# A change to a kernel

A Trainium2 kernel in raw Bass. Each change is traced through the code before it is run; then its result is given, and at the end why.

## The inputs

From the reference program:

~~~python
kernel_name = 'mk_seq_preln_d1_jaxref_r4_864439'
_drawn_inputs = setup_inputs
def setup_inputs(seed: int=0):
    np.random.seed(seed)
    _w = jnp.asarray
    def _L0_attn_setup():
        import jax, jax.numpy as jnp
        import numpy as np
        EPS = 1e-08
        def elu_feature_map(x):
            return jax.nn.elu(x) + 1.0
        key = jax.random.key(seed)
        ks = jax.random.split(key, 5)
        B, S, D = (2, 1024, 256)
        scale = 1.0 / np.sqrt(D).astype(np.float32)
        x = jax.random.normal(ks[0], (B, S, D), dtype=jnp.float32)
        Wq = jax.random.normal(ks[1], (D, D), dtype=jnp.float32) * scale
        Wk = jax.random.normal(ks[2], (D, D), dtype=jnp.float32) * scale
        Wv = jax.random.normal(ks[3], (D, D), dtype=jnp.float32) * scale
        Wo = jax.random.normal(ks[4], (D, D), dtype=jnp.float32) * scale
        return {'x': x, 'Wq': Wq, 'Wk': Wk, 'Wv': Wv, 'Wo': Wo}
    _L0_attn_in = _L0_attn_setup()
    def _L0_ffn_setup():
        import jax, jax.numpy as jnp
        import numpy as np
        E, H, I = (8, 256, 128)
        NG, TKG, TOPK = (4, 2, 4)
        SCALE = 2.5
        def _mlp(x, wg, wu, wd):
            return jax.nn.silu(x @ wg) * (x @ wu) @ wd
        key = jax.random.key(seed)
        ks = jax.random.split(key, 8)
        s = 0.02
        return {'hidden_states': jax.random.normal(ks[0], (32, 64, H), jnp.float32), 'gate_w': jax.random.normal(ks[1], (E, H), jnp.float32) * np.float32(np.sqrt(2.0 / H)), 'correction_bias': jnp.zeros((E,), jnp.float32), 'Wg': jax.random.normal(ks[2], (E, H, I), jnp.float32) * s, 'Wu': jax.random.normal(ks[3], (E, H, I), jnp.float32) * s, 'Wd': jax.random.normal(ks[4], (E, I, H), jnp.float32) * s, 'Wg_s': jax.random.normal(ks[5], (H, I), jnp.float32) * s, 'Wu_s': jax.random.normal(ks[6], (H, I), jnp.float32) * s, 'Wd_s': jax.random.normal(ks[7], (I, H), jnp.float32) * s}
    _L0_ffn_in = _L0_ffn_setup()
    _d = {'L0_attn_x': _L0_attn_in['x'], 'L0_attn_Wq': _L0_attn_in['Wq'], 'L0_attn_Wk': _L0_attn_in['Wk'], 'L0_attn_Wv': _L0_attn_in['Wv'], 'L0_attn_Wo': _L0_attn_in['Wo'], 'L0_ffn_gate_w': _L0_ffn_in['gate_w'], 'L0_ffn_correction_bias': _L0_ffn_in['correction_bias'], 'L0_ffn_Wg': _L0_ffn_in['Wg'], 'L0_ffn_Wu': _L0_ffn_in['Wu'], 'L0_ffn_Wd': _L0_ffn_in['Wd'], 'L0_ffn_Wg_s': _L0_ffn_in['Wg_s'], 'L0_ffn_Wu_s': _L0_ffn_in['Wu_s'], 'L0_ffn_Wd_s': _L0_ffn_in['Wd_s']}
    _x0 = _d['L0_attn_x']
    _d['L0_attn_x'] = jax.random.normal(jax.random.fold_in(jax.random.key(seed), 1), (16, 512, 256), dtype=_x0.dtype)
    del _x0
    return _d
def setup_inputs(seed=0):
    import zlib
    import numpy as np
    out = dict(_drawn_inputs(seed))
    spreads = {'L0_ffn_correction_bias': (0.0, 0.8)}
    factors = {'L0_attn_Wq': 4.311,
     'L0_ffn_gate_w': 4.889,
     'L0_ffn_Wg': 3.602,
     'L0_ffn_Wu': 3.56,
     'L0_ffn_Wd': 3.563,
     'L0_ffn_Wg_s': 4.876,
     'L0_ffn_Wu_s': 4.775,
     'L0_ffn_Wd_s': 4.799}
    for name, (base, spread) in spreads.items():
        noise = np.random.default_rng([zlib.crc32(name.encode()), seed]).standard_normal(out[name].shape)
        drawn = base * np.exp(spread * noise) if base else spread * noise
        out[name] = jnp.asarray(drawn.astype(out[name].dtype))
    for name, factor in factors.items():
        out[name] = (out[name] * factor).astype(out[name].dtype)
    return out
~~~

## The kernel

This version passes the check below. Parts that the changes do not touch are left out, as marked.

~~~python
import concourse.bass as bass
from concourse import mybir
from contextlib import ExitStack
import numpy as np
B, S, D = 16, 512, 256
H, DH = 16, 16
E, FF = 8, 128
GROUPS, TOP_GROUPS, TOP_K = 4, 2, 4
ROUTE_SCALE = 2.5
LN_EPS, ATT_EPS, ROUTE_EPS = 1e-5, 1e-8, 1e-20
P = 128
SUBS = S // P
KC = D // P
MH = P // DH
PAIRS = H // 2
PER_G = E // GROUPS
SLOTS = E + 1
ET, HR, CW, SM, GB = 3, 3, 4, 8, 3
SCHEDULE = (
    [("gate", 0), ("up", 0), ("turn", 0), ("turn", 1), ("split", 0), ("gate", 1), ("weights_turn", 0),
     ("k", 0), ("q", 0), ("up", 1), ("k", 1), ("q", 1), ("k_split", 0), ("q_split", 0),
     ("down", 0), ("v", 0), ("v", 1), ("split", 1), ("k_split", 1), ("q_split", 1), ("gate", 2),
# ... lines 23 to 34 left out
EXPERT_PARTS = ("gate", "up", "split", "down", "weights_turn", "result")
FIRST_NORM = [("ln1_stats", 0), ("ln1_apply", 0)]
ATTENTION = [x for x in SCHEDULE if x[0] not in EXPERT_PARTS]
EXPERTS = [x for x in SCHEDULE if x[0] in EXPERT_PARTS]
BANKED = ("turn", "v", "k", "q", "k_turn", "state", "scores", "den_turn", "spread", "wo")
def fills(part):
    name, i = part
    return [(name, 2 * i), (name, 2 * i + 1)] if name == "scores" else [part]
USE = {u: n for n, u in enumerate(u for x in SCHEDULE if x[0] in BANKED for u in fills(x))}
USES = len(USE)
assert USES % 2 == 0
def linear_attention_moe(nc, x, w_qkvo, w_gate_up, w_down, w_router, bias, consts, out):
    f32, f32r = mybir.dt.float32, mybir.dt.float32r
    ALU, ACT, AX = mybir.AluOpType, mybir.ActivationFunctionType, mybir.AxisListType
    ctx = ExitStack()
    with ctx:
        def sb(name, shape, dt=f32):
            return ctx.enter_context(nc.sbuf_tensor(name, shape, dt))
        def ps(name, shape):
            return ctx.enter_context(nc.psum_tensor(name, shape, f32))
        def sem(name):
            return ctx.enter_context(nc.semaphore(name))
        wa_hi, wa_lo = (sb(f"wa_{n}", [P, KC, 4 * D], f32r) for n in ("hi", "lo"))
        wg_hi, wg_lo = (sb(f"wg_{n}", [P, SLOTS, 2, KC, FF], f32r) for n in ("hi", "lo"))
        wd_hi, wd_lo = (sb(f"wd_{n}", [P, SLOTS, D], f32r) for n in ("hi", "lo"))
        wr_parts = sb("wr_parts", [P, KC, 2, E], f32r)
        wr_raw = sb("wr_raw", [P, KC, E])
# ... lines 62 to 73 left out
        at_hi, at_lo = (sb(f"at_{n}", [P, KC, S], f32r) for n in ("hi", "lo"))
        num_t = sb("num_t", [P, KC, S])
        norm2 = num_t[:, :, :].rearrange("p k (a d) -> p (k a) d", d=D)
        xt_hi, xt_lo = ([sb(f"xt_{n}{i}", [P, KC, S], f32r) for i in range(2)] for n in ("hi", "lo"))
        kf, qf = sb("kf", [P, KC, S]), sb("qf", [P, KC, S])
        expo = sb("expo", [P, 2, S])
        k_hi, k_lo = (sb(f"k_{n}", [P, KC, S], f32r) for n in ("hi", "lo"))
        q_hi, q_lo = (sb(f"q_{n}", [P, KC, 2, S], f32r) for n in ("hi", "lo"))
# ... lines 82 to 92 left out
        def compared(at, n):
            c, q = at + SUBS * n * 2 * n, SUBS * n * n
            return (spare[:, at:c].rearrange("p (s a t b) -> p s a t b", s=SUBS, a=n, t=2),
                    spare[:, c:c + q].rearrange("p (s a b) -> p s a b", s=SUBS, a=n))
# ... lines 97 to 111 left out
        stage = cw_all[:, :, :].rearrange("p (a s) n -> p a (s n)", a=2)
        et = sb("et", [P, ET, S])
        h_hi, h_lo = (sb(f"h_{n}", [P, HR, S], f32r) for n in ("hi", "lo"))
        bank = [ps(f"bank{i}", [P, S]) for i in range(2)]
# ... lines 116 to 118 left out
        cw_dram = nc.dram_tensor("cw_dram", [2, E, S], f32, kind="Internal").ap()
# ... lines 120 to 123 left out
        split_hi = sem("split_hi")
        split_lo = sem("split_lo")
        zeros_set = sem("zeros_set")
        x_loaded = sem("x_loaded")
        filled = sem("filled")
        drained = [sem(f"drained{i}") for i in range(2)]
# ... lines 130 to 151 left out
        cw_used = sem("cw_used")
        g_filled = sem("g_filled")
        g_drained = sem("g_drained")
# ... lines 155 to 159 left out
        chain_a, chain_e = sem("chain_a"), sem("chain_e")
        def wait(eng, s, value):
            if isinstance(value, int) and value <= 0:
                return
            eng.wait_ge(s, value)
        def wait_filled(eng, b, part):
            eng.wait_ge(filled, USES * b + USE[part] + 1)
        def wait_drained(eng, b, *parts, fill=None):
            need = [0, 0]
            for part in parts:
                n = USE[part]
                need[n % 2] = max(need[n % 2], n // 2 + 1)
            new = [USE[u] for u in fills(fill)] if fill else []
            for n in new:
                need[n % 2] = max(need[n % 2], n // 2)
            for j in range(2):
                if need[j] or j in [n % 2 for n in new]:
                    wait(eng, drained[j], USES // 2 * b + need[j])
        def bank_of(part):
            return bank[USE[part] % 2]
        def run(step, eng):
            step(FIRST_NORM, -2, -1, 0)
            step(ATTENTION, -1, -1, 1)
            step(SCHEDULE, 0, 0, 0)
            with eng.Fori(0, (B - 2) // 2) as k:
                step(SCHEDULE, k * 2 + 1, k, 1)
                step(SCHEDULE, k * 2 + 2, k + 1, 0)
            step(EXPERTS, B - 1, (B - 1) // 2, 1)
        PIECES = []
        for kc in range(KC):
            PIECES.append((w_qkvo[:, kc], 4 * D, wa_hi[:, kc], wa_lo[:, kc]))
        GU = 2 * KC * FF
# ... lines 192 to 199 left out
                           wd_hi[:, s:s + n].rearrange("p s n -> p (s n)"),
                           wd_lo[:, s:s + n].rearrange("p s n -> p (s n)")))
        NP = len(PIECES)
        SPLIT_EVERY = 4
        def piece_after(parts, t):
            n = KC + t // SPLIT_EVERY
            return n if parts is ATTENTION and t % SPLIT_EVERY == 0 and n <= NP else None
        block = ctx.enter_context(nc.Block())
        @block.sync
        def _(sp):
            def load_x(b):
                sp.dma_start(x_in[:, :, :], x_v[b] if isinstance(b, int) else
                             x_v[bass.ds(b, 1)].rearrange("a p s d -> p (a s) d")).then_inc(x_loaded, 16)
            load_x(0)
            sp.dma_start(cst[:, :], consts).then_inc(small_in, 16)
            sp.dma_start(bias_sb[:, :], bias.partition_broadcast(P)).then_inc(small_in, 16)
            sp.dma_start(wr_raw[:, :, :], w_router).then_inc(small_in, 16)
            for n, (src, cols, _, _) in enumerate(PIECES):
                if n >= 2:
                    sp.wait_ge(split_lo, n - 1)
                sp.dma_start(stage[:, n % 2, 0:cols], src).then_inc(staged[n % 2], 16)
            def step(parts, b, half, parity):
                a, pa = b + 1, 1 - parity
                for name, i in parts:
                    if name == "down" and i < E - CW:
                        load_cw(b, parity, i + CW)
                    elif name == "ln2_stats":
                        wait_drained(sp, a, ("wo", 1))
                        next_x(a)
                    elif name == "weights_turn":
                        sp.wait_ge(cwt_ready, b + 1)
                        sp.dma_start(cw_dram[parity].rearrange("e (s p) -> (e s) p", p=P), cw_t[:, :])\
                            .then_inc(cw_stored, 16)
                        if isinstance(b, int) and b == 0:
                            sp.wait_ge(split_lo, NP)
                        for e in range(CW):
                            load_cw(b, parity, e)
                    elif name == "result":
                        sp.wait_ge(y_drained, 2 * b + 2)
                        sp.dma_start(out_v[b] if isinstance(b, int) else
                                     out_v[bass.ds(b, 1)].rearrange("a p s d -> p (a s) d"),
                                     x_mid[parity][:, :, :]).then_inc(out_sent[parity], 16)
            def next_x(a):
                load_x((a + 1) % B)
            def load_cw(b, parity, e):
                if e == 0:
                    sp.wait_ge(cw_stored, 16 * b + 16)
                wait(sp, cw_used, E * b + e - CW + 1)
                sp.dma_start(cw_all[:, e % CW, :], cw_dram[parity, e].partition_broadcast(P))\
                    .then_inc(cw_loaded[e % CW], 16)
            run(step, sp)
            sp.wait_ge(out_sent[0], 16 * (B // 2))
            sp.wait_ge(out_sent[1], 16 * (B // 2))
            sp.wait_ge(x_loaded, 16 * (B + 1))
        @block.scalar
        def _(act):
            def weights_high(n):
                if n < NP:
                    _, cols, hi, _ = PIECES[n]
                    act.wait_ge(staged[n % 2], 16 * (n // 2 + 1))
                    nc.scalar.activation(hi, stage[:, n % 2, 0:cols], ACT.Copy).then_inc(split_hi, 1)
                else:
                    nc.scalar.activation(wr_parts[:, :, 0, :], wr_raw[:, :, :], ACT.Copy).then_inc(split_hi, 1)
            act.wait_ge(small_in, 48)
            for n in range(KC):
                weights_high(n)
            def step(parts, b, half, parity):
                a, pa = b + 1, 1 - parity
                def h_high(e):
                    if e == 0:
                        act.wait_ge(g_drained, 2 * SLOTS * b + 2)
                    else:
                        act.wait_ge(cw_used, E * b + e)
                    wait(act, down_done, SLOTS * b + e - HR + 1)
                    nc.scalar.activation(h_hi[:, e % HR, :], et[:, e % ET, :], ACT.Copy)\
                        .then_inc(h_hi_done, 1)
                for t, (name, i) in enumerate(parts):
                    part = (name, i)
                    if piece_after(parts, t) is not None:
                        weights_high(piece_after(parts, t))
                    if name == "gate":
                        act.wait_ge(g_filled, 2 * SLOTS * b + 2 * i + 1)
                        wait(act, h_lo_done, SLOTS * b + i - ET + 1)
                        nc.scalar.activation(et[:, i % ET, :], g_bank[2 * i % GB][:, :], ACT.Tanh,
                                             scale=0.5).then_inc(tanh_done, 1)
                    elif name == "split":
                        h_high(i)
                    elif name == "turn":
                        wait_filled(act, a, part)
                        dst = at_hi if i < 2 else xt_hi[pa]
                        nc.scalar.activation(dst[:, i % 2, :], bank_of(part)[:, :], ACT.Copy)\
                            .then_inc(turn_hi, 1)
                    elif name == "v":
                        if i == 0:
                            act.wait_ge(zeros_set, 1)
                        wait_filled(act, a, part)
                        nc.scalar.activation(v_win[:, 2 * i:2 * i + 2, :, 0:3:2, :]
                                             .rearrange("p s g t d -> p (s g) t d"),
                                             bank_of(part)[:, :].rearrange("p (g t d) -> p g t d", t=2, d=DH),
                                             ACT.Copy).then_inc(drained[USE[part] % 2], 1)
                    elif name in ("k", "q"):
                        n = 2 * i + (name == "q")
                        wait_filled(act, a, part)
                        if i > 0:
                            wait_drained(act, a, (name, i - 1))
                        nc.scalar.activation(expo[:, n % 2, :], bank_of(part)[:, :], ACT.Relu, scale=-1.0)\
                            .then_inc(relu_done, 1)
                        act.wait_ge(relu_done, 4 * a + n + 1)
                        nc.scalar.activation(expo[:, n % 2, :], expo[:, n % 2, :], ACT.Exp, scale=-1.0)\
                            .then_inc(exp_done, 1)
                    elif name == "k_split":
                        wait_drained(act, a, ("k", i))
                        nc.scalar.activation(k_hi[:, i, :], kf[:, i, :], ACT.Copy).then_inc(k_hi_done, 1)
                    elif name == "q_split":
                        wait_drained(act, a, ("q", i))
                        for j in range(2):
                            nc.scalar.activation(q_hi[:, i, j, :], qf[:, i, :], ACT.Copy,
                                                 scale=cst[:, C_EO + j:C_EO + j + 1]).then_inc(q_hi_done, 1)
                    elif name == "k_turn":
                        wait_filled(act, a, part)
                        nc.scalar.activation(k_tok[:, i, :, :].rearrange("p c d -> p (c d)"),
                                             bank_of(part)[:, 0:(SUBS - 1) * P], ACT.Copy)\
                            .then_inc(drained[USE[part] % 2], 1)
                    elif name == "den_turn":
                        act.wait_ge(rden_done, 2 * a + i + 1)
                        nc.scalar.activation(expo[:, i, :].rearrange("p (a d) -> p a d", d=DH),
                                             rden[:, i, :, :].rearrange("p s h -> p (s h)").unsqueeze(2)
                                             .broadcast_to([P, S // DH, DH]), ACT.Copy).then_inc(rden_wide, 1)
                    elif name == "inter" and i % 2 == 1:
                        act.wait_ge(o_filled, 2 * a + i // 2 + 1)
                        nc.scalar.activation(num_t[:, i // 2, :], o_bank[:, :], ACT.Copy).then_inc(num_done, 1)
                    elif name == "spread":
                        wait_drained(act, a, part)
                        nc.scalar.activation(at_hi[:, i, :], num_t[:, i, :], ACT.Copy).then_inc(att_hi_done, 1)
                    elif name == "route":
# ... lines 335 to 337 left out
                    elif name == "weights_turn":
                        act.wait_ge(cwt_filled, b + 1)
                        wait(act, cw_stored, 16 * b)
                        nc.scalar.activation(cw_t[:, :], o_bank[0:E * SUBS, 0:P], ACT.Copy)\
                            .then_inc(cwt_ready, 1)
            run(step, act)
        @block.gpsimd
        def _(pool):
            nc.gpsimd.memset(v_win[:, :, :, 1, :], 0.0).then_inc(zeros_set, 1)
            pool.wait_ge(small_in, 48)
            def step(parts, b, half, parity):
                a = b + 1
                def weigh(e):
                    if e == 0:
                        return
                    r = (e - 1) % CW
                    pool.wait_ge(cw_loaded[r], 16 * (E // CW * b + (e - 1) // CW + 1))
                    pool.wait_ge(g_drained, 2 * SLOTS * b + 2 * e + 2)
                    nc.gpsimd.tensor_tensor(et[:, e % ET, :], et[:, e % ET, :], cw_all[:, r, :], ALU.mult)\
                        .then_inc(cw_used, 1)
                def h_low(e):
                    pool.wait_ge(h_hi_done, SLOTS * b + e + 1)
                    nc.gpsimd.tensor_tensor(h_lo[:, e % HR, :], et[:, e % ET, :],
                                            h_hi[:, e % HR, :].bitcast(f32), ALU.subtract)\
                        .then_inc(h_lo_done, 1)
                for name, i in parts:
                    if name == "up":
                        weigh(i)
                    elif name == "split":
                        h_low(i)
                    elif name == "cum":
                        pool.wait_ge(cum_done, 2 * a + i + 1)
                        nc.gpsimd.tensor_tensor(expo[:, i, :], expo[:, i, :], qf[:, i, :], ALU.mult)\
                            .then_inc(qk_done, 1)
                    elif name in ("ln1_apply", "ln2_apply"):
                        pool.wait_ge(var_ready, 2 * a + (3 if name == "ln1_apply" else 2))
                        nc.gpsimd.tensor_tensor(rstd[:, :], veps[:, :], power, ALU.pow)\
                            .then_inc(rstd_ready, 1)
            run(step, pool)
        @block.vector
        def _(dve):
            dve.wait_ge(small_in, 48)
            def weights_low(n):
                dve.wait_ge(split_hi, n + 1)
                if n < NP:
                    _, cols, hi, lo = PIECES[n]
                    nc.vector.tensor_tensor(lo, stage[:, n % 2, 0:cols], hi.bitcast(f32), ALU.subtract)\
                        .then_inc(split_lo, 1)
                else:
                    nc.vector.tensor_tensor(wr_parts[:, :, 1, :], wr_raw[:, :, :],
                                            wr_parts[:, :, 0, :].bitcast(f32), ALU.subtract).then_inc(split_lo, 1)
            def step(parts, b, half, parity):
                a, pa = b + 1, 1 - parity
                own = [0 if parts is FIRST_NORM else CHAIN_A * a + CHAIN_NORM]
                def link(ins):
                    own[0] += 1
                    ins.then_inc(chain_a, 1)
                    dve.wait_ge(chain_a, own[0])
# ... lines 396 to 410 left out
                def layernorm_apply(src, norm, n):
                    dve.wait_ge(rstd_ready, n)
                    for s in range(SUBS):
                        last = nc.vector.tensor_scalar(norm[:, s, :], src[:, s, :], mean[:, s:s + 1],
                                                       rstd[:, s:s + 1], ALU.subtract, ALU.mult)
                    last.then_inc(norm_ready, 1)
                def beaten(values, n, cmp, eq, before, rank):
                    other = values.unsqueeze(2).broadcast_to([P, SUBS, n, n])
                    own_v = values.unsqueeze(3).broadcast_to([P, SUBS, n, n])
                    nc.vector.tensor_tensor(cmp[:, :, :, 0, :], other, own_v, ALU.is_gt)
                    link(nc.vector.tensor_tensor(eq[:, :, :, :], other, own_v, ALU.is_equal))
                    link(nc.vector.tensor_tensor(cmp[:, :, :, 1, :], eq[:, :, :, :],
                                                 before.unsqueeze(1).broadcast_to([P, SUBS, n, n]),
                                                 ALU.mult))
                    link(nc.vector.tensor_reduce(rank[:, :, :],
                                                 cmp[:, :, :, :, :].rearrange("p s a t b -> p (s a) (t b)"),
                                                 AX.X, ALU.add))
                if parts is ATTENTION:
                    for n in range(KC):
                        weights_low(n)
                for t, (name, i) in enumerate(parts):
                    part = (name, i)
                    if piece_after(parts, t) is not None:
                        weights_low(piece_after(parts, t))
                    if name == "gate":
                        dve.wait_ge(tanh_done, SLOTS * b + i + 1)
                        nc.vector.scalar_tensor_tensor(et[:, i % ET, :], et[:, i % ET, :], 1.0,
                                                       g_bank[2 * i % GB][:, :], ALU.add, ALU.mult)\
                            .then_inc(g_drained, 1)
                    elif name == "up":
                        dve.wait_ge(g_filled, 2 * SLOTS * b + 2 * i + 2)
                        dve.wait_ge(g_drained, 2 * SLOTS * b + 2 * i + 1)
                        nc.vector.scalar_tensor_tensor(et[:, i % ET, :], et[:, i % ET, :], 0.5,
                                                       g_bank[(2 * i + 1) % GB][:, :], ALU.mult, ALU.mult)\
                            .then_inc(g_drained, 1)
                    elif name == "result":
                        dve.wait_ge(down_done, SLOTS * b + SLOTS)
                        for j in range(2):
                            xm = x_mid[parity][:, 2 * j:2 * j + 2, :]
# ... lines 450 to 461 left out
                    elif name == "turn":
                        dve.wait_ge(turn_hi, 4 * a + i + 1)
                        dst, hi = (at_lo, at_hi) if i < 2 else (xt_lo[pa], xt_hi[pa])
                        nc.vector.tensor_tensor(dst[:, i % 2, :], bank_of(part)[:, :],
                                                hi[:, i % 2, :].bitcast(f32), ALU.subtract)\
                            .then_inc(drained[USE[part] % 2], 1)
                    elif name in ("k", "q"):
                        n = 2 * i + (name == "q")
                        dve.wait_ge(exp_done, 4 * a + n + 1)
                        dst = kf if name == "k" else qf
                        nc.vector.scalar_tensor_tensor(dst[:, i, :], bank_of(part)[:, :], 0.0,
                                                       expo[:, n % 2, :], ALU.max, ALU.add)\
                            .then_inc(drained[USE[part] % 2], 1)
                    elif name == "k_split":
                        dve.wait_ge(k_hi_done, 2 * a + i + 1)
                        nc.vector.tensor_tensor(k_lo[:, i, :], kf[:, i, :], k_hi[:, i, :].bitcast(f32),
                                                ALU.subtract).then_inc(k_lo_done, 1)
                    elif name == "q_split":
                        for j in range(2):
                            dve.wait_ge(q_hi_done, 4 * a + 2 * i + j + 1)
                            nc.vector.scalar_tensor_tensor(q_lo[:, i, j, :], qf[:, i, :],
                                                           cst[:, C_EO + j:C_EO + j + 1],
                                                           q_hi[:, i, j, :].bitcast(f32),
                                                           ALU.mult, ALU.subtract).then_inc(q_lo_done, 1)
                    elif name == "state":
                        wait_filled(dve, a, part)
                        nc.vector.tensor_tensor(st[:, :, :],
                                                bank_of(part)[:, 0:(SUBS - 1) * P].rearrange("p (c n) -> p c n", n=P),
                                                block_mask.unsqueeze(1).broadcast_to([P, SUBS - 1, P]), ALU.mult)\
                            .then_inc(drained[USE[part] % 2], 1)
                        wait_drained(dve, a, part)
                        for c in (2, 3):
                            if c == 3:
                                dve.wait_ge(state_done, 4 * a + 2 * i + 1)
                            nc.vector.tensor_tensor(st[:, c - 1, :], st[:, c - 2, :], st[:, c - 1, :],
                                                    ALU.add).then_inc(state_done, 1)
                    elif name == "cum":
                        wait_drained(dve, a, ("k", 1), ("q", 1))
                        nc.vector.tensor_tensor_scan(expo[:, i, :], one.broadcast_to([P, S]), kf[:, i, :], 0.0,
                                                     ALU.mult, ALU.add).then_inc(cum_done, 1)
                    elif name == "scores":
                        wait(dve, values_done, 4 * a + i // 2 - 1)
                        for use in fills(part):
                            wait_filled(dve, a, use)
                            nc.vector.tensor_tensor(scores[:, use[1] % SM, :, :],
                                                    bank_of(use)[:, :].rearrange("p (h q) -> p h q", h=4),
                                                    causal.unsqueeze(1).broadcast_to([P, 4, P]), ALU.mult)\
                                .then_inc(drained[USE[use] % 2], 1)
                    elif name == "den_turn":
                        wait_filled(dve, a, part)
                        nc.vector.tensor_reduce(den[:, :, :].rearrange("p s h -> p (s h)"),
                                                bank_of(part)[:, :].rearrange("p (a d) -> p a d", d=DH),
                                                AX.X, ALU.add).then_inc(drained[USE[part] % 2], 1)
                        wait_drained(dve, a, part)
                        link(nc.vector.tensor_scalar(den[:, :, :], den[:, :, :], ATT_EPS, None, ALU.add))
                        nc.vector.reciprocal(rden[:, i, :, :], den[:, :, :]).then_inc(rden_done, 1)
                        dve.wait_ge(rden_done, 2 * a + i + 1)
                    elif name == "spread":
                        wait_filled(dve, a, part)
                        dve.wait_ge(num_done, 2 * a + i + 1)
                        nc.vector.tensor_tensor(num_t[:, i, :], num_t[:, i, :], bank_of(part)[:, :], ALU.mult)\
                            .then_inc(drained[USE[part] % 2], 1)
                        dve.wait_ge(att_hi_done, 2 * a + i + 1)
                        nc.vector.tensor_tensor(at_lo[:, i, :], num_t[:, i, :], at_hi[:, i, :].bitcast(f32),
                                                ALU.subtract).then_inc(att_lo_done, 1)
                    elif name == "wo":
                        wait_filled(dve, a, part)
                        if i == 0:
                            wait(dve, out_sent[pa], 16 * half_of(b, half, parity))
                        nc.vector.tensor_tensor(x_mid[pa][:, 2 * i:2 * i + 2, :],
                                                bank_of(part)[:, :].rearrange("p (s d) -> p s d", s=2),
                                                x_in[:, 2 * i:2 * i + 2, :], ALU.add)\
                            .then_inc(drained[USE[part] % 2], 1)
                    elif name == "router":
                        dve.wait_ge(router_filled, a + 1)
                        nc.vector.tensor_reduce(
                            logit[:, :, :].rearrange("p s e -> p (s e)"),
                            o_bank[:, 0:SUBS * 2 * E].rearrange("p (s t e) -> p s e t", s=SUBS, t=2),
                            AX.X, ALU.add).then_inc(logit_ready, 1)
                    elif name == "route":
                        dve.wait_ge(expn_done, a + 1)
# ... lines 543 to 566 left out
            def half_of(b, half, parity):
                return half + 1 if parity == 1 else half
            run(step, dve)
        @block.tensor
        def _(pe):
            def product(dst, lhs, rhs, first, last, shared=False):
                (lh, ll), (rh, rl) = lhs, rhs
                for n, (l, r) in enumerate(((lh, rh), (lh, rl), (ll, rh))):
                    ins = nc.tensor.matmul(dst, l, r, start=first and n == 0, stop=last and n == 2,
                                           skip_group_check=shared)
                return ins
            def cols(parts, *index):
                return tuple(p[index] for p in parts)
            WA, WG, WD = (wa_hi, wa_lo), (wg_hi, wg_lo), (wd_hi, wd_lo)
            AT = (at_hi, at_lo)
            ALL = slice(None)
            def step(parts, b, half, parity):
                a, pa = b + 1, 1 - parity
                XT, XA = (xt_hi[parity], xt_lo[parity]), (xt_hi[pa], xt_lo[pa])
                for name, i in parts:
                    part = (name, i)
                    if name in BANKED and name != "scores":
                        bk = bank_of(part)
                    if name in ("gate", "up"):
                        n = 2 * i + (name == "up")
                        if i == 0 and name == "gate":
                            wait_drained(pe, b, ("turn", 3))
                        wait(pe, g_drained, 2 * SLOTS * b + n - GB + 1)
                        if isinstance(b, int) and b == 0:
                            pe.wait_ge(split_lo, KC + i // 2 + 1)
                        for kc in range(KC):
                            last = product(g_bank[n % GB][:, :], cols(WG, ALL, i, n % 2, kc, ALL),
# ... lines 599 to 611 left out
                    elif name == "turn":
# ... lines 613 to 615 left out
                        if i % 2 == 0:
                            pe.wait_ge(norm_ready, 2 * a + i // 2 + 1)
                        wait_drained(pe, a, fill=part)
                        for s in range(SUBS):
                            last = nc.tensor.transpose(bk[:, s * P:(s + 1) * P],
                                                       norm[:, s, (i % 2) * P:(i % 2 + 1) * P], ident)
                        last.then_inc(filled, 1)
                    elif name in ("v", "wo"):
                        if name == "v":
                            wait_drained(pe, a, ("turn", 0), ("turn", 1), fill=part)
                            if isinstance(a, int) and a == 0:
                                pe.wait_ge(split_lo, KC)
                        else:
                            wait_drained(pe, a, fill=part)
                            pe.wait_ge(att_lo_done, 2 * a + 2)
                        w0 = 2 * D if name == "v" else 3 * D
# ... lines 632 to 656 left out
                    elif name == "scores":
# ... lines 658 to 661 left out
                        for j in range(2):
                            cs = slice((c0 + j) * P, (c0 + j + 1) * P)
                            for n, (kp, qp) in enumerate(((k_hi, q_hi), (k_hi, q_lo), (k_lo, q_hi))):
                                for use in fills(part):
                                    g = use[1] % 4
                                    rows = slice(32 * g, 32 * g + 32)
                                    last = nc.tensor.matmul(
                                        bank_of(use)[:, j * 2 * P:(j + 1) * 2 * P].rearrange("p (h q) -> p h q", h=2),
                                        kp[rows, m, cs], qp[rows, m, :, cs], start=(n == 0), stop=(n == 2))
                                    if j == 1 and n == 2:
                                        last.then_inc(filled, 1)
                    elif name == "values":
                        m = i // 2
# ... lines 675 to 732 left out
CHAIN_NORM = 3
CHAIN_A = 2 * CHAIN_NORM + 2 + 16
C_IDENT = 0
C_CAUSAL = C_IDENT + P
C_BLOCK = C_CAUSAL + P
C_EO = C_BLOCK + P
C_TIE_E = C_EO + 2
C_TIE_G = C_TIE_E + E * E
C_POW = C_TIE_G + GROUPS * GROUPS
C_ONE = C_POW + SUBS
CONST_COLS = C_ONE + 1
# ... lines 744 to 756 left out
def kernel(**inputs):
# ... lines 758 to 761 left out
    gate = np.concatenate([g["ffn_Wg_s"][None], g["ffn_Wg"]])
    up = np.concatenate([g["ffn_Wu_s"][None], g["ffn_Wu"]])
# ... lines 764 to 776 left out
    for name, v in arrays.items():
        v = np.ascontiguousarray(v)
        ins[f"in_{name}"] = v
        args.append(nc.dram_tensor(f"in_{name}", v.shape, mybir.dt.from_np(v.dtype), kind="ExternalInput").ap())
    args.append(nc.dram_tensor("out_y", (B, S, D), mybir.dt.float32, kind="ExternalOutput").ap())
# ... lines 782 to 785 left out
~~~

## The check

Each version is built for the chip and then run in the instruction-level simulator with its race detector on. The run must end, and the outputs must be finite and agree with the reference within bounds. A version can fail by a data race, a semaphore race, a deadlock, NaN or inf, wrong values, a read of memory that it has not written, or a refusal by the build. The simulator fills memory that was never written with NaN and refuses most reads of bytes that still belong to an earlier tile.

## Change 1, to the kernel above

~~~diff
--- before.py
+++ after.py
@@ -40,9 +40,11 @@
 def fills(part):
     name, i = part
     return [(name, 2 * i), (name, 2 * i + 1)] if name == "scores" else [part]
-USE = {u: n for n, u in enumerate(u for x in SCHEDULE if x[0] in BANKED for u in fills(x))}
+def numbered(parts):
+    return {u: n for n, u in enumerate(u for x in parts if x[0] in BANKED for u in fills(x))}
+USE, FIRST_USE = numbered(SCHEDULE), numbered(ATTENTION)
 USES = len(USE)
-assert USES % 2 == 0
+assert USES % 2 == 0 and set(FIRST_USE) == set(USE)
 def linear_attention_moe(nc, x, w_qkvo, w_gate_up, w_down, w_router, bias, consts, out):
     f32, f32r = mybir.dt.float32, mybir.dt.float32r
     ALU, ACT, AX = mybir.AluOpType, mybir.ActivationFunctionType, mybir.AxisListType
@@ -162,21 +164,23 @@
             if isinstance(value, int) and value <= 0:
                 return
             eng.wait_ge(s, value)
+        def nth(b, use):
+            return (FIRST_USE if isinstance(b, int) and b == 0 else USE)[use]
         def wait_filled(eng, b, part):
-            eng.wait_ge(filled, USES * b + USE[part] + 1)
+            eng.wait_ge(filled, USES * b + nth(b, part) + 1)
         def wait_drained(eng, b, *parts, fill=None):
             need = [0, 0]
             for part in parts:
-                n = USE[part]
+                n = nth(b, part)
                 need[n % 2] = max(need[n % 2], n // 2 + 1)
-            new = [USE[u] for u in fills(fill)] if fill else []
+            new = [nth(b, u) for u in fills(fill)] if fill else []
             for n in new:
                 need[n % 2] = max(need[n % 2], n // 2)
             for j in range(2):
                 if need[j] or j in [n % 2 for n in new]:
                     wait(eng, drained[j], USES // 2 * b + need[j])
-        def bank_of(part):
-            return bank[USE[part] % 2]
+        def bank_of(b, part):
+            return bank[nth(b, part) % 2]
         def run(step, eng):
             step(FIRST_NORM, -2, -1, 0)
             step(ATTENTION, -1, -1, 1)
@@ -200,10 +204,10 @@
                            wd_hi[:, s:s + n].rearrange("p s n -> p (s n)"),
                            wd_lo[:, s:s + n].rearrange("p s n -> p (s n)")))
         NP = len(PIECES)
-        SPLIT_EVERY = 4
-        def piece_after(parts, t):
-            n = KC + t // SPLIT_EVERY
-            return n if parts is ATTENTION and t % SPLIT_EVERY == 0 and n <= NP else None
+        SPLIT_FROM, SPLIT_EVERY = 4, 4
+        def piece_before(parts, t):
+            n, left = divmod(t - SPLIT_FROM, SPLIT_EVERY)
+            return KC + n if parts is ATTENTION and n >= 0 and left == 0 and KC + n <= NP else None
         block = ctx.enter_context(nc.Block())
         @block.sync
         def _(sp):
@@ -266,17 +270,14 @@
             def step(parts, b, half, parity):
                 a, pa = b + 1, 1 - parity
                 def h_high(e):
-                    if e == 0:
-                        act.wait_ge(g_drained, 2 * SLOTS * b + 2)
-                    else:
-                        act.wait_ge(cw_used, E * b + e)
+                    act.wait_ge(g_drained, 2 * SLOTS * b + 2 * e + 2)
                     wait(act, down_done, SLOTS * b + e - HR + 1)
                     nc.scalar.activation(h_hi[:, e % HR, :], et[:, e % ET, :], ACT.Copy)\
                         .then_inc(h_hi_done, 1)
                 for t, (name, i) in enumerate(parts):
                     part = (name, i)
-                    if piece_after(parts, t) is not None:
-                        weights_high(piece_after(parts, t))
+                    if piece_before(parts, t) is not None:
+                        weights_high(piece_before(parts, t))
                     if name == "gate":
                         act.wait_ge(g_filled, 2 * SLOTS * b + 2 * i + 1)
                         wait(act, h_lo_done, SLOTS * b + i - ET + 1)
@@ -287,7 +288,7 @@
                     elif name == "turn":
                         wait_filled(act, a, part)
                         dst = at_hi if i < 2 else xt_hi[pa]
-                        nc.scalar.activation(dst[:, i % 2, :], bank_of(part)[:, :], ACT.Copy)\
+                        nc.scalar.activation(dst[:, i % 2, :], bank_of(a, part)[:, :], ACT.Copy)\
                             .then_inc(turn_hi, 1)
                     elif name == "v":
                         if i == 0:
@@ -295,14 +296,14 @@
                         wait_filled(act, a, part)
                         nc.scalar.activation(v_win[:, 2 * i:2 * i + 2, :, 0:3:2, :]
                                              .rearrange("p s g t d -> p (s g) t d"),
-                                             bank_of(part)[:, :].rearrange("p (g t d) -> p g t d", t=2, d=DH),
-                                             ACT.Copy).then_inc(drained[USE[part] % 2], 1)
+                                             bank_of(a, part)[:, :].rearrange("p (g t d) -> p g t d", t=2, d=DH),
+                                             ACT.Copy).then_inc(drained[nth(a, part) % 2], 1)
                     elif name in ("k", "q"):
                         n = 2 * i + (name == "q")
                         wait_filled(act, a, part)
                         if i > 0:
                             wait_drained(act, a, (name, i - 1))
-                        nc.scalar.activation(expo[:, n % 2, :], bank_of(part)[:, :], ACT.Relu, scale=-1.0)\
+                        nc.scalar.activation(expo[:, n % 2, :], bank_of(a, part)[:, :], ACT.Relu, scale=-1.0)\
                             .then_inc(relu_done, 1)
                         act.wait_ge(relu_done, 4 * a + n + 1)
                         nc.scalar.activation(expo[:, n % 2, :], expo[:, n % 2, :], ACT.Exp, scale=-1.0)\
@@ -318,8 +319,8 @@
                     elif name == "k_turn":
                         wait_filled(act, a, part)
                         nc.scalar.activation(k_tok[:, i, :, :].rearrange("p c d -> p (c d)"),
-                                             bank_of(part)[:, 0:(SUBS - 1) * P], ACT.Copy)\
-                            .then_inc(drained[USE[part] % 2], 1)
+                                             bank_of(a, part)[:, 0:(SUBS - 1) * P], ACT.Copy)\
+                            .then_inc(drained[nth(a, part) % 2], 1)
                     elif name == "den_turn":
                         act.wait_ge(rden_done, 2 * a + i + 1)
                         nc.scalar.activation(expo[:, i, :].rearrange("p (a d) -> p a d", d=DH),
@@ -345,6 +346,15 @@
         def _(pool):
             nc.gpsimd.memset(v_win[:, :, :, 1, :], 0.0).then_inc(zeros_set, 1)
             pool.wait_ge(small_in, 48)
+            def weights_low(n):
+                pool.wait_ge(split_hi, n + 1)
+                if n < NP:
+                    _, cols, hi, lo = PIECES[n]
+                    nc.gpsimd.tensor_tensor(lo, stage[:, n % 2, 0:cols], hi.bitcast(f32), ALU.subtract)\
+                        .then_inc(split_lo, 1)
+                else:
+                    nc.gpsimd.tensor_tensor(wr_parts[:, :, 1, :], wr_raw[:, :, :],
+                                            wr_parts[:, :, 0, :].bitcast(f32), ALU.subtract).then_inc(split_lo, 1)
             def step(parts, b, half, parity):
                 a = b + 1
                 def weigh(e):
@@ -352,7 +362,7 @@
                         return
                     r = (e - 1) % CW
                     pool.wait_ge(cw_loaded[r], 16 * (E // CW * b + (e - 1) // CW + 1))
-                    pool.wait_ge(g_drained, 2 * SLOTS * b + 2 * e + 2)
+                    pool.wait_ge(g_drained, 2 * SLOTS * b + 2 * e + 1)
                     nc.gpsimd.tensor_tensor(et[:, e % ET, :], et[:, e % ET, :], cw_all[:, r, :], ALU.mult)\
                         .then_inc(cw_used, 1)
                 def h_low(e):
@@ -360,8 +370,13 @@
                     nc.gpsimd.tensor_tensor(h_lo[:, e % HR, :], et[:, e % ET, :],
                                             h_hi[:, e % HR, :].bitcast(f32), ALU.subtract)\
                         .then_inc(h_lo_done, 1)
-                for name, i in parts:
-                    if name == "up":
+                if parts is ATTENTION:
+                    for n in range(KC):
+                        weights_low(n)
+                for t, (name, i) in enumerate(parts):
+                    if piece_before(parts, t) is not None:
+                        weights_low(piece_before(parts, t))
+                    if name == "gate":
                         weigh(i)
                     elif name == "split":
                         h_low(i)
@@ -377,15 +392,6 @@
         @block.vector
         def _(dve):
             dve.wait_ge(small_in, 48)
-            def weights_low(n):
-                dve.wait_ge(split_hi, n + 1)
-                if n < NP:
-                    _, cols, hi, lo = PIECES[n]
-                    nc.vector.tensor_tensor(lo, stage[:, n % 2, 0:cols], hi.bitcast(f32), ALU.subtract)\
-                        .then_inc(split_lo, 1)
-                else:
-                    nc.vector.tensor_tensor(wr_parts[:, :, 1, :], wr_raw[:, :, :],
-                                            wr_parts[:, :, 0, :].bitcast(f32), ALU.subtract).then_inc(split_lo, 1)
             def step(parts, b, half, parity):
                 a, pa = b + 1, 1 - parity
                 own = [0 if parts is FIRST_NORM else CHAIN_A * a + CHAIN_NORM]
@@ -425,13 +431,8 @@
                     link(nc.vector.tensor_reduce(rank[:, :, :],
                                                  cmp[:, :, :, :, :].rearrange("p s a t b -> p (s a) (t b)"),
                                                  AX.X, ALU.add))
-                if parts is ATTENTION:
-                    for n in range(KC):
-                        weights_low(n)
-                for t, (name, i) in enumerate(parts):
+                for name, i in parts:
                     part = (name, i)
-                    if piece_after(parts, t) is not None:
-                        weights_low(piece_after(parts, t))
                     if name == "gate":
                         dve.wait_ge(tanh_done, SLOTS * b + i + 1)
                         nc.vector.scalar_tensor_tensor(et[:, i % ET, :], et[:, i % ET, :], 1.0,
@@ -439,7 +440,10 @@
                             .then_inc(g_drained, 1)
                     elif name == "up":
                         dve.wait_ge(g_filled, 2 * SLOTS * b + 2 * i + 2)
-                        dve.wait_ge(g_drained, 2 * SLOTS * b + 2 * i + 1)
+                        if i == 0:
+                            dve.wait_ge(g_drained, 2 * SLOTS * b + 1)
+                        else:
+                            dve.wait_ge(cw_used, E * b + i)
                         nc.vector.scalar_tensor_tensor(et[:, i % ET, :], et[:, i % ET, :], 0.5,
                                                        g_bank[(2 * i + 1) % GB][:, :], ALU.mult, ALU.mult)\
                             .then_inc(g_drained, 1)
@@ -462,16 +466,16 @@
                     elif name == "turn":
                         dve.wait_ge(turn_hi, 4 * a + i + 1)
                         dst, hi = (at_lo, at_hi) if i < 2 else (xt_lo[pa], xt_hi[pa])
-                        nc.vector.tensor_tensor(dst[:, i % 2, :], bank_of(part)[:, :],
+                        nc.vector.tensor_tensor(dst[:, i % 2, :], bank_of(a, part)[:, :],
                                                 hi[:, i % 2, :].bitcast(f32), ALU.subtract)\
-                            .then_inc(drained[USE[part] % 2], 1)
+                            .then_inc(drained[nth(a, part) % 2], 1)
                     elif name in ("k", "q"):
                         n = 2 * i + (name == "q")
                         dve.wait_ge(exp_done, 4 * a + n + 1)
                         dst = kf if name == "k" else qf
-                        nc.vector.scalar_tensor_tensor(dst[:, i, :], bank_of(part)[:, :], 0.0,
+                        nc.vector.scalar_tensor_tensor(dst[:, i, :], bank_of(a, part)[:, :], 0.0,
                                                        expo[:, n % 2, :], ALU.max, ALU.add)\
-                            .then_inc(drained[USE[part] % 2], 1)
+                            .then_inc(drained[nth(a, part) % 2], 1)
                     elif name == "k_split":
                         dve.wait_ge(k_hi_done, 2 * a + i + 1)
                         nc.vector.tensor_tensor(k_lo[:, i, :], kf[:, i, :], k_hi[:, i, :].bitcast(f32),
@@ -486,9 +490,9 @@
                     elif name == "state":
                         wait_filled(dve, a, part)
                         nc.vector.tensor_tensor(st[:, :, :],
-                                                bank_of(part)[:, 0:(SUBS - 1) * P].rearrange("p (c n) -> p c n", n=P),
+                                                bank_of(a, part)[:, 0:(SUBS - 1) * P].rearrange("p (c n) -> p c n", n=P),
                                                 block_mask.unsqueeze(1).broadcast_to([P, SUBS - 1, P]), ALU.mult)\
-                            .then_inc(drained[USE[part] % 2], 1)
+                            .then_inc(drained[nth(a, part) % 2], 1)
                         wait_drained(dve, a, part)
                         for c in (2, 3):
                             if c == 3:
@@ -504,14 +508,14 @@
                         for use in fills(part):
                             wait_filled(dve, a, use)
                             nc.vector.tensor_tensor(scores[:, use[1] % SM, :, :],
-                                                    bank_of(use)[:, :].rearrange("p (h q) -> p h q", h=4),
+                                                    bank_of(a, use)[:, :].rearrange("p (h q) -> p h q", h=4),
                                                     causal.unsqueeze(1).broadcast_to([P, 4, P]), ALU.mult)\
-                                .then_inc(drained[USE[use] % 2], 1)
+                                .then_inc(drained[nth(a, use) % 2], 1)
                     elif name == "den_turn":
                         wait_filled(dve, a, part)
                         nc.vector.tensor_reduce(den[:, :, :].rearrange("p s h -> p (s h)"),
-                                                bank_of(part)[:, :].rearrange("p (a d) -> p a d", d=DH),
-                                                AX.X, ALU.add).then_inc(drained[USE[part] % 2], 1)
+                                                bank_of(a, part)[:, :].rearrange("p (a d) -> p a d", d=DH),
+                                                AX.X, ALU.add).then_inc(drained[nth(a, part) % 2], 1)
                         wait_drained(dve, a, part)
                         link(nc.vector.tensor_scalar(den[:, :, :], den[:, :, :], ATT_EPS, None, ALU.add))
                         nc.vector.reciprocal(rden[:, i, :, :], den[:, :, :]).then_inc(rden_done, 1)
@@ -519,8 +523,8 @@
                     elif name == "spread":
                         wait_filled(dve, a, part)
                         dve.wait_ge(num_done, 2 * a + i + 1)
-                        nc.vector.tensor_tensor(num_t[:, i, :], num_t[:, i, :], bank_of(part)[:, :], ALU.mult)\
-                            .then_inc(drained[USE[part] % 2], 1)
+                        nc.vector.tensor_tensor(num_t[:, i, :], num_t[:, i, :], bank_of(a, part)[:, :], ALU.mult)\
+                            .then_inc(drained[nth(a, part) % 2], 1)
                         dve.wait_ge(att_hi_done, 2 * a + i + 1)
                         nc.vector.tensor_tensor(at_lo[:, i, :], num_t[:, i, :], at_hi[:, i, :].bitcast(f32),
                                                 ALU.subtract).then_inc(att_lo_done, 1)
@@ -529,9 +533,9 @@
                         if i == 0:
                             wait(dve, out_sent[pa], 16 * half_of(b, half, parity))
                         nc.vector.tensor_tensor(x_mid[pa][:, 2 * i:2 * i + 2, :],
-                                                bank_of(part)[:, :].rearrange("p (s d) -> p s d", s=2),
+                                                bank_of(a, part)[:, :].rearrange("p (s d) -> p s d", s=2),
                                                 x_in[:, 2 * i:2 * i + 2, :], ALU.add)\
-                            .then_inc(drained[USE[part] % 2], 1)
+                            .then_inc(drained[nth(a, part) % 2], 1)
                     elif name == "router":
                         dve.wait_ge(router_filled, a + 1)
                         nc.vector.tensor_reduce(
@@ -585,8 +589,10 @@
                 XT, XA = (xt_hi[parity], xt_lo[parity]), (xt_hi[pa], xt_lo[pa])
                 for name, i in parts:
                     part = (name, i)
+                    if name in ("k", "q", "v") and isinstance(a, int) and a == 0:
+                        pe.wait_ge(split_lo, KC)
                     if name in BANKED and name != "scores":
-                        bk = bank_of(part)
+                        bk = bank_of(a, part)
                     if name in ("gate", "up"):
                         n = 2 * i + (name == "up")
                         if i == 0 and name == "gate":
@@ -623,8 +629,6 @@
                     elif name in ("v", "wo"):
                         if name == "v":
                             wait_drained(pe, a, ("turn", 0), ("turn", 1), fill=part)
-                            if isinstance(a, int) and a == 0:
-                                pe.wait_ge(split_lo, KC)
                         else:
                             wait_drained(pe, a, fill=part)
                             pe.wait_ge(att_lo_done, 2 * a + 2)
@@ -666,7 +670,7 @@
                                     g = use[1] % 4
                                     rows = slice(32 * g, 32 * g + 32)
                                     last = nc.tensor.matmul(
-                                        bank_of(use)[:, j * 2 * P:(j + 1) * 2 * P].rearrange("p (h q) -> p h q", h=2),
+                                        bank_of(a, use)[:, j * 2 * P:(j + 1) * 2 * P].rearrange("p (h q) -> p h q", h=2),
                                         kp[rows, m, cs], qp[rows, m, :, cs], start=(n == 0), stop=(n == 2))
                                     if j == 1 and n == 2:
                                         last.then_inc(filled, 1)
~~~

### Trace

1. The hunks, in order.
 - `numbered`, `FIRST_USE`: a second numbering for a first pass, and a longer assert.
 - `nth`, `wait_filled`, `wait_drained`, `bank_of(b, part)`: thresholds of `filled`/`drained` and the choice of `bank[0/1]` go through `nth`.
 - `piece_before`: weight pieces start at t=4 instead of 0.
 - ACT: `h_high` waits `g_drained` instead of `cw_used`. `bank_of(a, ...)` and `nth` replace the old forms.
 - Pool: gains `weights_low` (`stage`, `*_lo`, `wr_parts`, `split_lo`). `weigh` moves from "up" to "gate" and waits one `g_drained` less.
 - DVE: loses `weights_low`. "up" with i>0 waits `cw_used`.
 - PE: the `split_lo` wait moves from v to k, q and v.

2. Does `FIRST_USE` differ from `USE`, so that banks or counts drift between passes? `ATTENTION` filters `SCHEDULE` by `x[0] not in EXPERT_PARTS`. No `BANKED` name is in `EXPERT_PARTS`, so both enumerations visit the same items in the same order and the dictionaries are equal. The assert holds. For a=0, `nth` returns the same number as before. For a=1 and register values it returns `USE`. Every printed call has two arguments, so this hunk changes no instruction.

3. Do the pieces still fit the step? `stage` holds 2 × 1024 fp32 columns. A gate/up slot takes 512 columns, so nine slots make five pieces, which agrees with the PE wait `KC + i // 2 + 1`. Down slots of 256 columns make three more at four per piece, assuming the partly left-out list is cut that way. NP is then 2+5+3=10, and n=2..10 run at t=4,8,...,36. ATTENTION must hold at least 37 entries. The parts visible in the branches give turns 4, k/q/v 6, splits 4, k_turn/state/cum 6, scores 8 and values about 4. With inter 4, den_turn/spread/wo 6, norms 4 and router/route 2, the total is about 48. The last piece at t=36 therefore exists, and it precedes the router near the end.

4. Can the piece chain deadlock now that Pool does the low half? SP sends piece n after `split_lo` n-1. ACT `weights_high(n)` at t waits `staged`; Pool `weights_low(n)` at the same t waits `split_hi` n+1.
 - First: pieces 0 and 1 are staged without a wait, ACT converts them before `run`, and Pool subtracts them at the head of ATTENTION. Before that Pool waits for `small_in` 48, and in FIRST_NORM only for `var_ready` 1, which DVE supplies from x.
 - Middle: piece 5 (t=16) needs `split_lo` 4, so piece 3, at t=8.
 - Last: piece 9 needs `split_lo` 8, so piece 7, at t=24.
 Each wait points to an earlier place. Pool's "cum" waits for DVE at its own position, which depends on k and q before it. No cycle forms.

5. Is `stage` overwritten early? Piece n+2 waits `split_lo` n+1, raised by Pool's completed subtraction of piece n. That subtraction waited `split_hi`, so ACT's read is over too. The later use of these bytes as `cw_all` waits `split_lo, NP` on SP. Only Pool increments `split_lo`, so the counts keep one source.

6. Are the moved operands legal on Pool? All are SBUF: `stage` fp32, `hi.bitcast(f32)`, output f32r. `h_low` already has this operand mix on this engine. Pool has waited `small_in` 48 before reading `wr_raw`. The Trainium skill's PSUM page bars GpSimd from PSUM; no new Pool operand is there.

7. Which orders did DVE's queue give that are now gone? k and q reach PE through turns drained by DVE, which used to come after `weights_low(0..1)`. The new line `if name in ("k", "q", "v") ... pe.wait_ge(split_lo, KC)` replaces that explicitly for a=0. Gate and up wait `split_lo, KC + i // 2 + 1`, reaching 7 at i=8, so gate/up pieces 2..6 are covered.
 The down and router branches of PE are left out. Whether they name `split_lo` cannot be read. What prints is that `h_lo_done` and `rstd_ready` are raised by Pool after the moved work: `split` in the first full step, and `ln2_apply` if it stands after t=36. That gives no visible failure, but it leaves some doubt.

8. Expert chain, e=1, b=0. DVE gate raises `g_drained` to 3. Pool `weigh(1)` waits `2 * e + 1` = 3, so it multiplies the finished `(tanh+1)*g`. It raises `cw_used` to 1. DVE up 1 waits `cw_used, E * b + i` = 1, multiplies by 0.5 and the up bank, and raises `g_drained` to 4. ACT `h_high(1)` waits 2e+2 = 4. Pool `h_low` follows `h_hi_done`.
 For e=8: 17, then `cw_used` 8, then 18. For b=1 the bases are 18 and 8, so e=1 waits 21 and 9. For e=0 there is no weigh; up waits 1 and `h_high` waits 2. The numbers agree.

9. Could `et` be overwritten while in use? Slot e%3 is refilled by ACT after `h_lo_done` 9b+e-2, meaning `h_low(e-3)` has completed. That follows the weigh, up and `h_high` of the same slot through the chain in step 8. Pool's in-place multiply and DVE's in-place multiply are separated by `cw_used`, so the cross-engine order is by semaphore, not queue order.

10. Does Pool block too early? The schedule prints `("gate", 1), ("weights_turn", 0), ... ("up", 1)`. At gate 1, Pool waits for `cw_loaded[0]`, which SP starts at weights_turn, a later position: a backward edge. SP needs `cwt_ready`, from ACT at weights_turn, which needs `cwt_filled` from PE.
 PE's preceding gate 1 (n=2) needs `g_drained` 18b+0. ACT's preceding split 0 needs `g_drained` 18b+2 and old `down_done`; its gate 1 needs an old `h_lo_done`. None needs Pool at or after gate 1; `load_cw(0..3)` needs `cw_used` at most 8b, already reached. DVE stands at up 1 only after weights_turn in position, so PE and ACT reach it first. The edge is harmless.

11. Later loads: `load_cw(4)` is issued at down 0 after `cw_used` 8b+1, from weigh 1. weigh 5 needs it, and down 0 is printed before gate 2. `load_cw(7)` is issued at down 3 after `cw_used` 8b+4, needed by weigh 8 at gate 8. Much of that schedule is left out, but the ET and HR rings keep downs close behind gates. The `cw_all` slot is still freed by the weigh that read it.

12. Values: the multiplication by the routing weight moves before the factor 0.5·up. The product is the same up to fp32 rounding, and slot 0 stays unweighted.

13. Weighing: no printed line yields a fault. The riskiest new access is Pool's in-place weigh between the two DVE multiplies, closed by `dve.wait_ge(cw_used, E * b + i)`. The early block at gate 1 closes by step 10. Residual doubt sits in the left-out router and down waits. The forecast is a pass.

Verdict before the run: it passes the check (chance of passing: 88 in 100).

### Result

The version passed the check.

## Why change 1 passed

A near version failed with a data race:

~~~text
RaceCondition: Single-core race (core 0)
READ(wa_lo) without proper synchronization with prior op WRITE(wa_lo) which is Pool instruction #8, but this READ is only synchronized with Pool instructions through #7.
Prior Instruction I-972 :  PL TensorTensor wait:S[split_hi]>=1 out=[dt.float32r@wa_lo_set:[[2048, 128], [1, 1024]]] in=[dt.float32@cw_all_set:[[2048, 128], [1, 1024]], dt.float32@wa_hi_set:[[2048, 128], [1, 1024]]] op=AluOpType.subtract  update:S[split_lo]++1
[cut]
~~~

From that version to this one:

~~~diff
--- before.py
+++ after.py
@@ -590,4 +590,6 @@
                 for name, i in parts:
                     part = (name, i)
+                    if name in ("k", "q", "v") and isinstance(a, int) and a == 0:
+                        pe.wait_ge(split_lo, KC)
                     if name in BANKED and name != "scores":
                         bk = bank_of(a, part)
@@ -628,6 +630,4 @@
                         if name == "v":
                             wait_drained(pe, a, ("turn", 0), ("turn", 1), fill=part)
-                            if isinstance(a, int) and a == 0:
-                                pe.wait_ge(split_lo, KC)
                         else:
                             wait_drained(pe, a, fill=part)
~~~

The change moves `weights_low` from DVE to Pool, and with it the writer of `wa_lo`. In the earlier kernel DVE wrote both pieces before it drained a turn. The k, q and v products consume the turned activations, so DVE's in-order queue and `drained` protected `wa_lo` there even for k and q. (PE's own k/q branch is left out.) With Pool writing, no turn vouches for it.

The printed schedule has `("k", 0), ("q", 0)` before `("v", 0)`, so a wait inside the v branch comes too late. The line that holds is `if name in ("k", "q", "v") and isinstance(a, int) and a == 0:` with `pe.wait_ge(split_lo, KC)`. KC is 2, both `wa` pieces, and only Pool raises `split_lo`. Later passes read unchanged weights.

The near version had that wait under `if name == "v":` only. Its message reports a READ of `wa_lo` against I-972, the Pool subtract that waits `split_hi` >= 1, so piece 0. The reader is likely the first k product; the message as printed does not name it. The rule comes from the code and the message: a cross-engine read needs a wait, direct or through a chain of semaphores, that orders it after the new writer.

The other moved order, weigh before up, is closed by `dve.wait_ge(cw_used, E * b + i)`.

On a chip. No chip run of this version is shown, and a pass in the simulator leaves that open.

The trace in hindsight. The forecast was right. Step 7 decided it: it asked which orders DVE's queue had given, and found the `split_lo` wait that now covers k, q and v at a=0. The near version shows that this was the live risk, although step 13 named the weigh as the riskiest access. The piece cut in step 3, the entry count, and the down and router waits in step 7 rested on left-out lines. The pass settles those doubts for the simulator run only.

To carry over. When a writer moves to another engine, list every reader that was ordered only through the old engine's queue, and place the new wait before the first such reader in schedule order, here k rather than v.
